# A change to a kernel

A Trainium2 kernel in raw Bass. Each change is traced through the code before it is run; then its result is given, and at the end why.

## The kernel

This version passes the check below. Parts that the changes do not touch are left out, as marked.

~~~python
import concourse.bass as bass
from concourse import mybir
from contextlib import ExitStack
import math
def perceiver_block(nc, x, ctx, mask, Wq, Wk, Wv, Wo, w_qkv, w_out, q_gain, router_w, router_b,
                    gate_up, gate_up_bias, down, down_bias, rope, out):
    f32, f32r, bf16, u8 = mybir.dt.float32, mybir.dt.float32r, mybir.dt.bfloat16, mybir.dt.uint8
    ALU, ACT, AX = mybir.AluOpType, mybir.ActivationFunctionType, mybir.AxisListType
    P = 128
    B, T, D = x.shape
    KEYS, DV = ctx.shape[1], ctx.shape[2]
    DC = D // P
    H = Wq.shape[1] // P
    G = Wk.shape[1] // P
    KB = KEYS // P
    PAIRS = B * G
    SH = 16
    SD = D // SH
    E, TWO_I = gate_up.shape[0], gate_up.shape[2]
    IC = TWO_I // 2 // P
    SCALE = 1.0 / math.sqrt(P)
    MASKED = 3.0e38
    CAUSAL = -3.0e38
    LN_EPS, UNIT_EPS = 1e-5, 1e-6
    ALPHA, LIMIT = 1.702, 7.0
    es = ExitStack()
    with es:
        at = {"next": (nc.sbuf_base + 63) // 64 * 64}
        def size(dt):
            return {f32: 4, f32r: 4, bf16: 2, u8: 1}[dt]
        def sb(name, shape, dt, over=None):
            n = size(dt)
            for s in shape[1:]:
                n *= s
            n = (n + 31) // 32 * 32
            if over is None:
                offset = at["next"]
                at["next"] += n
            else:
                offset = over["next"]
                over["next"] += n
                assert over["next"] <= over["end"], name
            return nc.alloc_sbuf_tensor_at(name, shape, dt, offset=offset)
        def region(nbytes):
            start = at["next"]
            at["next"] += nbytes
            return lambda skip=0: {"next": start + skip, "end": start + nbytes}
        def sem(name):
            return es.enter_context(nc.semaphore(name))
# ... lines 50 to 54 left out
        att_acc = sb("att_acc", [P, B, 2, D], f32)
        w_qkv_s = sb("w_qkv_s", [P, DC, 3 * D], f32)
        w_out_s = sb("w_out_s", [P, DC, D], f32)
        gain_b = sb("gain_b", [P, SH], f32)
        rope_s = sb("rope_s", [P, 2, SD], f32)
        router_wT = sb("router_wT", [P, DC, E], f32)
        router_bb = sb("router_bb", [P, E], f32)
        gu_biasT = sb("gu_biasT", [P, IC, 2, E], f32)
        down_b = sb("down_b", [E, D], f32)
        causal = sb("causal", [P, P], f32)
        lower = sb("lower", [P, E, E], f32)
        minus_half = sb("minus_half", [P, 2 * SH], f32)
        ln_st = sb("ln_st", [P, 3, B, 6], f32)
        ln_mv = sb("ln_mv", [P, 3, B, 2], f32)
        ln_ve = sb("ln_ve", [P, 3, B], f32)
        ln_rs = sb("ln_rs", [P, 3, B], f32)
        row_max = sb("row_max", [P, 2, 8], f32)
        neg_max = sb("neg_max", [P, 2, 2], f32)
        row_sum = sb("row_sum", [P, 2, 4], f32)
        head_sum = sb("head_sum", [P, 2, 2], f32)
        head_inv = sb("head_inv", [P, 2, 2], f32)
        q_pair = sb("q_pair", [P, 2 * P], f32)
        u_s = sb("u_s", [P, 2 * P], f32)
# ... lines 78 to 118 left out
        EA, DA = 3, 2
# ... lines 120 to 132 left out
        part = KB * P * 4
        def per_row(name, shape, dt, piece, skip):
            out_ = []
            for b in range(B):
                o = r_ctx((2 * piece + b) * part + skip)
                out_.append(sb(f"{name}{b}", [P] + shape, dt, o))
                assert o["next"] <= r_ctx()["next"] + (2 * piece + b + 1) * part, name
            return out_
# ... lines 141 to 143 left out
        h1 = per_row("h1", [D], f32, 0, 7168)
        sq = per_row("sq", [2 * D], f32, 1, 0)
        res = per_row("res", [D], f32, 1, 0)
        hT1 = per_row("hT1", [DC * P], f32, 1, 2048)
# ... lines 148 to 151 left out
        yT = per_row("yT", [DC * P], f32, 1, 7168)
        sm1 = per_row("sm1", [SH, P], f32, 2, 0)
        p1T = per_row("p1T", [2, 4, P], f32, 3, 0)
        x1 = per_row("x1", [D], f32, 3, 4096)
        x2 = per_row("x2", [D], f32, 3, 5120)
        hT2 = per_row("hT2", [DC, T], f32, 3, 6144)
# ... lines 158 to 160 left out
        norm_s = per_row("norm_s", [4, 2 * SH], f32, 0, 7168)
# ... lines 162 to 164 left out
        gap = per_row("gap", [4], f32, 1, 1088)
        rank = per_row("rank", [E], f32, 1, 1120)
# ... lines 167 to 169 left out
        ps = es.enter_context(nc.psum_tensor("ps", [P, 8 * 512], f32))
        def bank(k, n=512):
            return ps[:, 512 * k:512 * k + n]
# ... lines 173 to 185 left out
        u_ready, u_copied, proj_ready, proj_added = sem("u_ready"), sem("u_copied"), sem("proj_ready"), sem("proj_added")
        sums_ready, inv_ready = sem("sums_ready"), sem("inv_ready")
# ... lines 188 to 192 left out
        def engines_of(task):
            kind, n = task
            if kind == "ctx":
                return ("act", "dve")
            if kind == "wp":
                return ("act",) if n % 2 else ("dve",)
            return ("act",) if kind in on_act else ("dve",)
        def evacuated(task):
            e = engines_of(task)[-1]
            upto = prep[:prep.index(task) + 1]
            return (prep_act if e == "act" else prep_dve), sum(e in engines_of(t) for t in upto)
        n_act = sum("act" in engines_of(t) for t in prep)
        n_dve = sum("dve" in engines_of(t) for t in prep)
        def pair_loop(eng, body):
            body(0, 0)
            body(1, 1)
            with eng.Fori(1, G // 2) as two:
                body(two * 2, 2)
                body(two * 2 + 1, 3)
            for m in range(G, PAIRS + 2):
                body(m, m)
        def wait_above(eng, s, value, at_value):
            if at_value > 0:
                eng.wait_ge(s, value)
        def live(p):
            return 0 <= p < PAIRS
        def norm_count(n, b):
            return b if n == 0 else B + 2 * b + n - 1
        def norm_stats(dve, n, b, src):
            k = norm_count(n, b)
            dve.bn_stats(ln_st[:, n, b, :], src).then_inc(ln_stat, 1)
            dve.wait_ge(ln_stat, k + 1)
            dve.bn_aggr(ln_mv[:, n, b, :], ln_st[:, n, b, :]).then_inc(ln_aggr, 1)
            dve.wait_ge(ln_aggr, k + 1)
            dve.tensor_scalar(ln_ve[:, n, b:b + 1], ln_mv[:, n, b, 1:2], LN_EPS, None, ALU.add).then_inc(ln_var, 1)
        def norm_root(pool, n, b):
            k = norm_count(n, b)
            pool.wait_ge(ln_var, k + 1)
            pool.tensor_tensor(ln_rs[:, n, b:b + 1], ln_ve[:, n, b:b + 1], minus_half[:, 0:1], ALU.pow).then_inc(ln_rstd, 1)
        def norm_apply(dve, n, b, src, dst):
            k = norm_count(n, b)
            dve.wait_ge(ln_rstd, k + 1)
            dve.tensor_scalar(dst, src, ln_mv[:, n, b, 0:1], ln_rs[:, n, b:b + 1], ALU.subtract, ALU.mult).then_inc(ln_out, 1)
        s_ = {name: sem(name) for name in (
            "qkz_clear", "norm_sums", "norm_inv", "up_min", "up_ready", "qk_pe", "squares", "self_nb",
            "self_exp", "self_pT", "self_y", "pT_act", "gap", "gap_exp", "gate_min", "tanh_ready",
            "res_added", "att_sum", "x1_ready", "norm_a", "norm_gain", "normed", "rotated", "qk_final",
            "self_scores", "self_max", "pT_dve", "self_inv", "y_ready", "self_proj", "x2_ready",
            "router_ready", "lg", "top", "cmp", "before", "above", "ranked", "gap_one", "second", "gap_inv",
            "both", "gates_ready", "gatesT", "gatesT_copied", "bias_ready", "res_init", "gu_pe", "glu",
            "down_ready", "act_ready", "hT1_pe", "hT1_ready", "v_pe", "v_ready", "qkTa_ready", "qkTb_ready",
            "yT_pe", "yT_ready", "hT2_pe", "hT2_ready", "qkTa_pe", "qkTb_pe",)}.__getitem__
        A_BANK, B_BANK = 2, 3
        def run_steps(eng, step, steps):
            for name, n in steps:
                step(eng, name, n)
        SELF = ["x1", "h1", "hT1", "qk", "v", "gain", "unit", "rope", "qkTa", "qkTb", "S0", "S1", "S2", "S3",
                "T0", "T1", "Y0", "T2", "Y1", "T3", "Y2", "Y3", "y", "yT", "proj", "h2", "hT2", "router", "rank", "weigh",
                "gT", "bias"]
        SELF_0 = [(name, 0) for name in SELF]
        BESIDE = {}
        for n, step in enumerate(SELF_0):
            BESIDE[G + 2 + n // 8, n % 8] = [step]
        TAIL = [(name, 1) if isinstance(name, str) else ("expert", name) for name in (
            "x1", "h1", 0, "hT1", "qk", 1, "v", "gain", "unit", "rope", 2, "qkTa", "qkTb", "S0", 3, "S1", "S2", "S3", 4,
            "T0", "T1", "Y0", "T2", 5, "Y1", "T3", "Y2", "Y3", 6, "y", "yT", 7, "proj", "h2", "hT2", "router", 8, "rank",
            "weigh", "gT", 9, "bias", 10, 11, 12, 13, 14, 15, 16, 17)]
        def pool_step(pool, name, b):
            if name == "x1":
                pool.wait_ge(proj_added, G * (b + 1))
                pool.memset(qkz[b][:, :, :], 0.0).then_inc(s_("qkz_clear"), 1)
                norm_root(pool, 1, b)
            elif name == "qk":
                pool.wait_ge(s_("norm_sums"), b + 1)
                pool.tensor_tensor(norm_s[b][:, 2, :], norm_s[b][:, 1, :], minus_half[:, :], ALU.pow).then_inc(s_("norm_inv"), 1)
            elif name == "proj":
                norm_root(pool, 2, b)
            elif name == "expert" and b < B * E:
                pool.wait_ge(s_("up_min"), b + 1)
                pool.tensor_scalar(up_1[:, b % 2, :], up_c[:, b % 2, :], -LIMIT, 1.0, ALU.max, ALU.add).then_inc(s_("up_ready"), 1)
        def act_step(act, name, b):
            def copy_out(wait_for, dst, src, done):
                act.wait_ge(s_(wait_for), b + 1)
                act.activation(dst, src, ACT.Copy).then_inc(s_(done), 1)
            if name == "hT1":
                copy_out("hT1_pe", hT1[b][:, :], bank(A_BANK, DC * P), "hT1_ready")
            elif name == "qk":
                act.wait_ge(s_("qk_pe"), b + 1)
                act.activation(sq[b][:, :], bank(B_BANK), ACT.Square).then_inc(s_("squares"), 1)
            elif name == "v":
                copy_out("v_pe", v1[b][:, :], bank(A_BANK, D), "v_ready")
# ... lines 284 to 287 left out
            elif name[0] == "S":
                g = int(name[1])
                act.wait_ge(s_("self_nb"), 4 * b + g + 1)
                for n in range(4 * g, 4 * g + 4):
                    last = act.activation(sm1[b][:, n, :], sm1[b][:, n, :], ACT.Exp, bias=stat_s[:, b, 1, n:n + 1],
                                          accum_out=stat_s[:, b, 2, n:n + 1])
                last.then_inc(s_("self_exp"), 1)
            elif name in ("T0", "T2"):
                g = int(name[1])
                act.wait_ge(s_("self_pT"), 4 * b + g + 1)
                if g == 2:
                    act.wait_ge(s_("self_y"), 4 * b + 1)
                act.activation(p1T[b][:, 0, :, :], bank(A_BANK), ACT.Copy).then_inc(s_("pT_act"), 1)
            elif name == "yT":
                copy_out("yT_pe", yT[b][:, :], bank(A_BANK, DC * P), "yT_ready")
            elif name == "hT2":
                copy_out("hT2_pe", hT2[b][:, :, :], bank(A_BANK, DC * P), "hT2_ready")
            elif name == "rank":
                act.wait_ge(s_("gap"), b + 1)
                act.activation(gap[b][:, 1:2], gap[b][:, 0:1], ACT.Exp).then_inc(s_("gap_exp"), 1)
            elif name == "expert" and b < B * E:
                act.wait_ge(s_("gate_min"), b + 1)
                act.activation(tanh_s[:, b % 2, :], gate_s[:, b % 2, :], ACT.Tanh, scale=ALPHA / 2).then_inc(s_("tanh_ready"), 1)
            elif name == "expert" and b == B * E:
                store(act, 0)
        def store(act, b=B - 1):
            act.wait_ge(s_("res_added"), E * (b + 1))
            act.dma_start(out[b], res[b][:, :]).then_inc(out_stored, 16)
            if b == B - 1:
                act.wait_ge(out_stored, 16 * B)
        def dve_step(dve, name, b):
            if name == "x1":
                dve.wait_ge(proj_added, G * (b + 1))
                dve.tensor_tensor(y1[b][:, :], att_acc[:, b, 0, :], att_acc[:, b, 1, :], ALU.add).then_inc(s_("att_sum"), 1)
                dve.wait_ge(s_("att_sum"), b + 1)
                dve.scalar_tensor_tensor(out=x1[b][:, :], in0=y1[b][:, :], scalar=attend[:, b:b + 1], in1=xt[:, b, :],
                                         op0=ALU.mult, op1=ALU.add).then_inc(s_("x1_ready"), 1)
                dve.wait_ge(s_("x1_ready"), b + 1)
                norm_stats(dve, 1, b, x1[b][:, :])
            elif name == "h1":
                norm_apply(dve, 1, b, x1[b][:, :], h1[b][:, :])
            elif name == "qk":
                dve.wait_ge(s_("squares"), b + 1)
                dve.tensor_reduce(norm_s[b][:, 0, :], sq[b][:, :].rearrange("p (h d) -> p h d", d=SD), AX.X, ALU.add).then_inc(s_("norm_a"), 1)
                dve.wait_ge(s_("norm_a"), b + 1)
                dve.tensor_scalar(norm_s[b][:, 1, :], norm_s[b][:, 0, :], UNIT_EPS, None, ALU.add).then_inc(s_("norm_sums"), 1)
            elif name == "unit":
                dve.wait_ge(s_("norm_inv"), b + 1)
                dve.wait_ge(small_in, 16 * 6)
                dve.tensor_tensor(norm_s[b][:, 3, 0:SH], norm_s[b][:, 2, 0:SH], gain_b[:, :], ALU.mult)
                dve.tensor_copy(norm_s[b][:, 3, SH:2 * SH], norm_s[b][:, 2, SH:2 * SH]).then_inc(s_("norm_gain"), 1)
                dve.wait_ge(s_("norm_gain"), b + 1)
                dve.wait_ge(s_("qkz_clear"), b + 1)
                qk_v = bank(B_BANK).rearrange("p (w n two d) -> p w n two d", w=2, two=2, d=SD)
                rg_v = norm_s[b][:, 3, :].rearrange("p (w n two) -> p w n two", w=2, two=2)
                for w in range(2):
                    dve.tensor_tensor(even[b][:, w], qk_v[:, w, :, 0, :], rg_v[:, w, :, 0:1].broadcast_to([P, SH // 2, SD]), ALU.mult)
                    dst = qkz[b][:, 1 + w, :].rearrange("p (n two d) -> p n two d", two=2, d=SD)
                    last = dve.tensor_tensor(dst[:, :, 1, :], qk_v[:, w, :, 1, :], rg_v[:, w, :, 1:2].broadcast_to([P, SH // 2, SD]), ALU.mult)
                last.then_inc(s_("normed"), 1)
            elif name == "rope":
                dve.wait_ge(s_("normed"), b + 1)
                ev = even[b][:, :, :, :].rearrange("p w n d -> p (w n) d")
                ra = rot_a[b][:, :, :, :].rearrange("p w n d -> p (w n) d")
                rb = rot_b[b][:, :, :, :].rearrange("p w n d -> p (w n) d")
                HD = SD // 2
                dve.tensor_tensor(ra, ev, rope_s[:, 0:1, :].broadcast_to([P, SH, SD]), ALU.mult)
                dve.tensor_tensor(rb[:, :, 0:HD], ev[:, :, HD:SD], rope_s[:, 1:2, 0:HD].broadcast_to([P, SH, HD]), ALU.mult)
                dve.tensor_tensor(rb[:, :, HD:SD], ev[:, :, 0:HD], rope_s[:, 1:2, HD:SD].broadcast_to([P, SH, HD]), ALU.mult)\
                    .then_inc(s_("rotated"), 1)
                dve.wait_ge(s_("rotated"), b + 1)
                for w in range(2):
                    dst = qkz[b][:, 2 * w, :].rearrange("p (n two d) -> p n two d", two=2, d=SD)
                    last = dve.tensor_tensor(dst[:, :, 0, :], rot_a[b][:, w], rot_b[b][:, w], ALU.add)
                last.then_inc(s_("qk_final"), 1)
            elif name[0] == "S":
                g = int(name[1])
                dve.wait_ge(consts_ready, 2)
                dve.wait_ge(s_("self_scores"), 4 * b + g + 1)
                for r in range(4):
                    n = 4 * g + r
                    last = dve.tensor_tensor_reduce(sm1[b][:, n, :], bank(A_BANK + g % 2)[:, r * P:(r + 1) * P], causal[:, :],
                                                    1.0, CAUSAL, ALU.add, ALU.max, stat_s[:, b, 0, n:n + 1])
                last.then_inc(s_("self_max"), 1)
                dve.wait_ge(s_("self_max"), 4 * b + g + 1)
                dve.tensor_scalar(stat_s[:, b, 1, 4 * g:4 * g + 4], stat_s[:, b, 0, 4 * g:4 * g + 4], -1.0, None, ALU.mult)\
# ... lines 374 to 380 left out
            elif name == "y":
# ... lines 382 to 388 left out
                for c in range(2):
                    for r in range(2):
                        last = dve.tensor_tensor(o_v[:, c, :, r, :], y_v[:, c, :, r, :],
                                                 l_v[:, c, :, r:r + 1].broadcast_to([P, 4, SD]), ALU.mult)
                last.then_inc(s_("y_ready"), 1)
            elif name == "proj":
                dve.wait_ge(s_("self_proj"), b + 1)
                dve.tensor_tensor(x2[b][:, :], x1[b][:, :], bank(B_BANK, D), ALU.add).then_inc(s_("x2_ready"), 1)
                dve.wait_ge(s_("x2_ready"), b + 1)
                norm_stats(dve, 2, b, x2[b][:, :])
            elif name == "h2":
                norm_apply(dve, 2, b, x2[b][:, :], h1[b][:, :])
            elif name == "router":
                dve.wait_ge(s_("router_ready"), b + 1)
                dve.tensor_tensor(lg[b][:, :], bank(B_BANK, E), router_bb[:, :], ALU.add).then_inc(s_("lg"), 1)
                dve.wait_ge(s_("lg"), b + 1)
                dve.max(top[b][:, :], lg[b][:, :]).then_inc(s_("top"), 1)
# ... lines 406 to 409 left out
                dve.wait_ge(s_("top"), b + 1)
                dve.tensor_tensor(gap[b][:, 0:1], top[b][:, 1:2], top[b][:, 0:1], ALU.subtract).then_inc(s_("gap"), 1)
            elif name == "rank":
                dve.wait_ge(s_("cmp"), b + 1)
                dve.tensor_tensor(cmp_b[b][:, :, :], cmp_b[b][:, :, :], lower[:, :, :], ALU.mult).then_inc(s_("before"), 1)
                dve.wait_ge(s_("before"), b + 1)
                dve.tensor_tensor(cmp_a[b][:, :, :], cmp_a[b][:, :, :], cmp_b[b][:, :, :], ALU.add).then_inc(s_("above"), 1)
                dve.wait_ge(s_("above"), b + 1)
                dve.tensor_reduce(rank[b][:, :], cmp_a[b][:, :, :], AX.X, ALU.add).then_inc(s_("ranked"), 1)
            elif name == "weigh":
                dve.wait_ge(s_("gap_exp"), b + 1)
                dve.tensor_scalar(gap[b][:, 2:3], gap[b][:, 1:2], 1.0, None, ALU.add).then_inc(s_("gap_one"), 1)
                dve.wait_ge(s_("ranked"), b + 1)
                dve.tensor_scalar(pick[b][:, 0, :], rank[b][:, :], 1.0, gap[b][:, 1:2], ALU.is_equal, ALU.mult).then_inc(s_("second"), 1)
                dve.wait_ge(s_("gap_one"), b + 1)
                dve.reciprocal(gap[b][:, 3:4], gap[b][:, 2:3]).then_inc(s_("gap_inv"), 1)
                dve.wait_ge(s_("second"), b + 1)
                dve.scalar_tensor_tensor(out=pick[b][:, 1, :], in0=rank[b][:, :], scalar=0.0, in1=pick[b][:, 0, :],
                                         op0=ALU.is_equal, op1=ALU.add).then_inc(s_("both"), 1)
                dve.wait_ge(s_("gap_inv"), b + 1)
                dve.wait_ge(s_("both"), b + 1)
                dve.tensor_scalar(gates[b][:, 0, :], pick[b][:, 1, :], gap[b][:, 3:4], None, ALU.mult)
                dve.tensor_scalar(gates[b][:, 1, :], pick[b][:, 1, :], gap[b][:, 3:4], 0.5, ALU.mult, ALU.mult).then_inc(s_("gates_ready"), 1)
            elif name == "gT":
                dve.wait_ge(s_("gatesT"), b + 1)
# ... lines 435 to 470 left out
        def pe_step(pe, name, b):
# ... lines 472 to 558 left out
            elif name == "expert":
# ... lines 560 to 578 left out
                if n >= 2:
# ... lines 580 to 584 left out
                    if o >= 2:
                        pe.wait_ge(s_("res_added"), o - 1)
                    w = down_a[:, e] if e < DA else down_b_[:, e - DA]
                    for ic in range(IC):
# ... lines 589 to 593 left out
        def _(sp):
# ... lines 595 to 597 left out
            for b in range(B):
                if b == 0:
                    sp.dma_start(ctx_s[:, 0:KB, :], ctx_v[:, 0]).then_inc(ctx_in[0], 16)
                    for i in range(4):
                        w = H * P // 4
                        sp.dma_start(wq_s[:, :, i * w:(i + 1) * w],
                                     Wq.rearrange("(c p) n -> p c n", p=P)[:, :, i * w:(i + 1) * w]).then_inc(wq_in[i], 16)
                else:
                    sp.dma_start(ctx_s[:, KB:2 * KB, :], ctx_v[:, 1]).then_inc(ctx_in[1], 16)
            sp.dma_start(wv_s[:, :], Wv).then_inc(wv_in, 16)
            sp.dma_start(wo_s[:, :, :], Wo.rearrange("(h p) n -> p h n", p=P)).then_inc(wo_in, 16)
# ... lines 609 to 626 left out
        def _(pool):
            pool.memset(ident[:, :], 0.0).then_inc(pool_set, 1)
            pool.memset(minus_half[:, :], -0.5).then_inc(pool_set, 1)
            pool.memset(causal[:, :], 0.0).then_inc(pool_set, 1)
            pool.memset(lower[:, :, :], 1.0).then_inc(pool_set, 1)
# ... lines 632 to 640 left out
            def split_ctx(j):
                part = slice(4 * j, 4 * j + 4)
                pool.wait_ge(ctx_rounded, j + 1)
                pool.tensor_tensor(ctx_lo[:, part, :], ctx_s[:, part, :], ctx_hi[:, part, :].bitcast(f32), ALU.subtract)\
                    .then_inc(ctx_split, 1)
            def split_q(m, par, m_at):
                if m_at >= 2:
                    pool.wait_ge(scores_ready, 8 * (m - 1))
                wait_above(pool, q_split_ready, m, m_at)
                src = qp[:, bass.ds(m * (2 * P), 2 * P)]
                pool.tensor_copy(q_pair[:, :], src)
                pool.tensor_copy(qs_hi[:, par, :], src).then_inc(q_hi_ready, 1)
                pool.wait_ge(q_hi_ready, m + 1)
                pool.tensor_tensor(qs_lo[:, par, :], q_pair[:, :], qs_hi[:, par, :].bitcast(f32), ALU.subtract)\
                    .then_inc(q_split_ready, 1)
# ... lines 656 to 658 left out
            pool.wait_ge(s, v)
            split_q(0, 0, 0)
            split_q(1, 1, 1)
            with pool.Fori(1, G // 2) as two:
                split_q(two * 2, 0, 2)
                split_q(two * 2 + 1, 1, 3)
            for m in range(G, PAIRS):
                split_q(m, m % 2, m)
                if m == G + 3:
                    run_steps(pool, pool_step, [("x1", 0), ("qk", 0)])
                if m == G + 5:
                    run_steps(pool, pool_step, [("proj", 0)])
            run_steps(pool, pool_step, TAIL)
        @block.tensor
        def _(pe):
            pe.wait_ge(ident_ready, 1)
            for k, task in enumerate(prep):
                kind, n = task
                if k >= 8:
                    s, v = evacuated(prep[k - 8])
                    pe.wait_ge(s, v)
                bk = bank(k % 8)
                if kind in ("wkT", "wvT"):
                    pe.wait_ge(wk_in if kind == "wkT" else wv_in, 16)
                    src = wk_s if kind == "wkT" else wv_s
                    for i in range(4):
# ... lines 685 to 733 left out
            def body(m, a):
                par = a % 2
                for i in range(8):
                    if live(a):
                        b, h = a // G, i // 4
                        if i == 0:
                            pe.wait_ge(q_split_ready, m + 1)
                        wait_above(pe, scores_drained, 8 * m + i - 1, 8 * a + i - 1)
                        dst = bank(i % 2)
                        keys = slice((i % 4) * 512, (i % 4 + 1) * 512)
                        qh, ql = qs_hi[:, par, h * P:(h + 1) * P], qs_lo[:, par, h * P:(h + 1) * P]
                        pe.matmul(dst, qh, ctxT_hi[:, b, keys], start=True, stop=False)
                        pe.matmul(dst, qh, ctxT_lo[:, b, keys], start=False, stop=False)
                        mm = pe.matmul(dst, ql, ctxT_hi[:, b, keys], start=False, stop=True)
                        mm.then_inc(scores_ready, 1)
                    d = 1 if i >= 2 else 2
                    t = (i - 2) % 8
                    if live(a - d) or live(a - (1 if i >= 4 else 2)):
                        wait_above(pe, lo_ready, 8 * m + i - 11, 8 * a + i - 11)
                    if live(a - d):
                        if t % 4 == 0:
                            pe.wait_ge(exps, 4 * (m - d) + 3 + t // 4)
                        for j in range(4):
                            kb, h = 2 * t + j // 2, j % 2
                            mm = pe.transpose(bank(4 + t % 2)[:, j * P:(j + 1) * P],
                                              probs[:, (a - d) % 2, h, kb * P:(kb + 1) * P], ident[:, :])
                        mm.then_inc(pT_ready, 1)
                    d = 1 if i >= 4 else 2
                    t = (i - 4) % 8
                    if live(a - d):
                        b = (a - d) // G
                        if t == 0:
                            wait_above(pe, u_copied, m - d, a - d)
                        for j in range(2):
                            kb = 2 * t + j
                            hi, lo = pT_hi[:, t % 4, j * 2 * P:(j + 1) * 2 * P], pT_lo[:, t % 4, j * 2 * P:(j + 1) * 2 * P]
                            ch, cl = ctx_hi[:, b * KB + kb, :], ctx_lo[:, b * KB + kb, :]
                            pe.matmul(bank(6, 2 * P), ch, hi, start=(kb == 0), stop=False)
                            pe.matmul(bank(6, 2 * P), ch, lo, start=False, stop=False)
                            mm = pe.matmul(bank(6, 2 * P), cl, hi, start=False, stop=(kb == KB - 1))
                        if t == 7:
                            mm.then_inc(u_ready, 1)
                    if i == 6 and live(a - 2):
                        b = (a - 2) // G
                        pe.wait_ge(u_copied, m - 1)
                        wait_above(pe, proj_added, m - 2, a - 2)
                        for h in range(2):
                            w = wprime_v[:, bass.ds((m - 2 - G * b) * (2 * D) + h * D, D)]
                            mm = pe.matmul(bank(7)[:, h * D:(h + 1) * D], u_s[:, h * P:(h + 1) * P], w, start=True, stop=True)
                        mm.then_inc(proj_ready, 1)
                    run_steps(pe, pe_step, BESIDE.get((m, i), ()) if isinstance(m, int) else ())
            wprime_v = wprime[:, :, :].rearrange("p h n -> p (h n)")
            pair_loop(pe, body)
            run_steps(pe, pe_step, TAIL)
        @block.scalar
        def _(act):
            act.dma_start(mask_u8[:, :, :].rearrange("p b n -> p (b n)"), mask.rearrange("b n -> (b n)").partition_broadcast(P)).then_inc(mask_in, 16)
            act.dma_start(gu_bias[:, :], gate_up_bias).then_inc(small_in, 16)
            act.dma_start(router_s[:, :], router_w).then_inc(small_in, 16)
            act.dma_start(router_bb[:, :], router_b.partition_broadcast(P)).then_inc(small_in, 16)
            act.dma_start(gain_b[:, :], q_gain.partition_broadcast(P)).then_inc(small_in, 16)
            act.dma_start(rope_s[:, :, :], rope).then_inc(small_in, 16)
            act.dma_start(down_b[:, :], down_bias).then_inc(small_in, 16)
            for k, task in enumerate(prep):
# ... lines 798 to 800 left out
                if kind == "ctx":
                    if n % 4 == 0:
                        act.wait_ge(ctx_in[n // 4], 16)
                    act.activation(ctx_hi[:, 4 * n:4 * n + 4, :], ctx_s[:, 4 * n:4 * n + 4, :], ACT.Copy).then_inc(ctx_rounded, 1)
                act.wait_ge(prep_pe, k + 1)
                bk = bank(k % 8)
# ... lines 807 to 811 left out
                    o_ = qT[:, n % 2, :]
                elif kind == "wvT":
                    o_ = wvT[:, 4 * n:4 * n + 4, :].rearrange("p g c -> p (g c)")
                elif kind == "wp":
                    o_ = wprime[:, 2 * n:2 * n + 2, :].rearrange("p g c -> p (g c)")
                act.activation(o_, bk, ACT.Copy).then_inc(prep_act, 1)
            act.wait_ge(ctx_split, 8)
            def body(m, a):
                for i in range(8):
                    if i == 4 and live(a - 2):
                        act.wait_ge(u_ready, m - 1)
                        act.activation(u_s[:, :], bank(6, 2 * P), ACT.Copy).then_inc(u_copied, 1)
                    d = 1 if i >= 2 else 2
                    t = (i - 2) % 8
                    if live(a - d):
                        act.wait_ge(pT_ready, 8 * m + i - 9)
                        act.activation(pT_hi[:, t % 4, :], bank(4 + t % 2), ACT.Copy).then_inc(hi_ready, 1)
                    if i % 2 == 1:
                        d, h, half = (0, 0, (i - 5) // 2) if i >= 5 else (1, 1, (i - 1) // 2)
                        if live(a - d):
                            par, c = (a - d) % 2, 2 * h + half
                            act.wait_ge(nb_ready, 2 * (m - d) + h + 1)
                            act.activation(probs[:, par, h, half * 1024:(half + 1) * 1024],
                                           scores[:, h, half * 1024:(half + 1) * 1024], ACT.Exp,
                                           bias=neg_max[:, par, h:h + 1], scale=SCALE,
                                           accum_out=row_sum[:, par, c:c + 1]).then_inc(exps, 1)
                    run_steps(act, act_step, BESIDE.get((m, i), ()) if isinstance(m, int) else ())
            pair_loop(act, body)
            run_steps(act, act_step, TAIL)
            store(act)
        @block.vector
        def _(dve):
            dve.memset(att_acc[:, :, :, :], 0.0).then_inc(acc_clear, 1)
            dve.wait_ge(x_in, 16)
            for b in range(B):
                norm_stats(dve, 0, b, xt[:, b, :])
            for b in range(B):
                norm_apply(dve, 0, b, xt[:, b, :], h0[:, b, :])
            for k, task in enumerate(prep):
# ... lines 851 to 854 left out
                if kind == "ctx":
# ... lines 856 to 860 left out
                    if n == 3:
                        dve.wait_ge(mask_in, 16)
                        dve.tensor_scalar(mask_bias[:, :, :], mask_u8[:, :, :], 1.0, MASKED, ALU.subtract, ALU.mult).then_inc(mask_ready, 1)
                        dve.tensor_reduce(attend[:, :], mask_u8[:, :, :], AX.X, ALU.max).then_inc(mask_ready, 1)
                    continue
# ... lines 866 to 874 left out
                elif kind == "qp":
                    for b in range(B):
                        last = dve.tensor_copy(qp[:, (b * G + n) * 2 * P:(b * G + n + 1) * 2 * P].rearrange("p (h t) -> p h t", h=2),
                                               bk.rearrange("p (h b t) -> p h b t", h=2, b=B)[:, :, b, :])
                    last.then_inc(prep_dve, 1)
                    continue
                elif kind == "wp":
                    o_ = wprime[:, 2 * n:2 * n + 2, :].rearrange("p g c -> p (g c)")
                dve.tensor_copy(o_, bk).then_inc(prep_dve, 1)
            dve.wait_ge(ctx_split, 8)
            dve.wait_ge(mask_ready, 2)
            dve.wait_ge(acc_clear, 2)
            def body(m, a):
                for i in range(8):
                    d = 1 if i >= 2 else 2
                    t = (i - 2) % 8
                    if live(a):
                        dve.wait_ge(scores_ready, 8 * m + i + 1)
                        wait_above(dve, exps, 4 * m + i // 2 - 3, 4 * a + i // 2 - 3)
                        wait_above(dve, scores_drained, 8 * m + i, 8 * a + i)
                    if live(a - d):
                        dve.wait_ge(hi_ready, 8 * m + i - 9)
                        dve.tensor_tensor(pT_lo[:, t % 4, :], bank(4 + t % 2), pT_hi[:, t % 4, :].bitcast(f32),
                                          ALU.subtract).then_inc(lo_ready, 1)
                    if live(a):
                        b, h, par = a // G, i // 4, a % 2
                        keys = slice((i % 4) * 512, (i % 4 + 1) * 512)
                        dve.tensor_tensor_reduce(scores[:, h, keys], bank(i % 2), mask_bias[:, b, keys], 1.0,
                                                 row_max[:, par, i - 1:i] if i % 4 else -MASKED,
                                                 ALU.add, ALU.max, row_max[:, par, i:i + 1]).then_inc(scores_drained, 1)
                        if i % 4 == 3:
                            dve.wait_ge(scores_drained, 8 * m + i + 1)
                            dve.tensor_scalar(neg_max[:, par, h:h + 1], row_max[:, par, i:i + 1], -SCALE, None,
                                              ALU.mult).then_inc(nb_ready, 1)
                    if i == 6 and live(a - 1):
                        par = (a - 1) % 2
                        dve.wait_ge(exps, 4 * m)
                        dve.tensor_reduce(head_sum[:, par, :], row_sum[:, par, :].rearrange("p (h two) -> p h two", two=2),
                                          AX.X, ALU.add).then_inc(sums_ready, 1)
                        dve.wait_ge(sums_ready, m)
                        dve.reciprocal(head_inv[:, par, :], head_sum[:, par, :]).then_inc(inv_ready, 1)
                    if i == 7 and live(a - 2):
                        b, par = (a - 2) // G, a % 2
                        dve.wait_ge(proj_ready, m - 1)
                        wait_above(dve, proj_added, m - 2, a - 2)
                        dve.wait_ge(inv_ready, m - 1)
                        for h in range(2):
                            last = dve.scalar_tensor_tensor(out=att_acc[:, b, h, :], in0=bank(7)[:, h * D:(h + 1) * D],
                                                            scalar=head_inv[:, par, h:h + 1], in1=att_acc[:, b, h, :],
                                                            op0=ALU.mult, op1=ALU.add)
                        last.then_inc(proj_added, 1)
                    run_steps(dve, dve_step, BESIDE.get((m, i), ()) if isinstance(m, int) else ())
            pair_loop(dve, body)
            run_steps(dve, dve_step, TAIL)
_INS = ['x', 'ctx_1024', 'mask_BxS2_bf1', 'L0_xattn_Wq', 'L0_xattn_Wk', 'L0_xattn_Wv', 'L0_xattn_Wo', 'L0_attn_w_qkv',
        'L0_attn_w_out', 'L0_attn_q_gain', 'L0_ffn_router_weight', 'L0_ffn_router_bias', 'L0_ffn_gate_up_proj',
        'L0_ffn_gate_up_proj_bias', 'L0_ffn_down_proj', 'L0_ffn_down_proj_bias']
_OUTS = [((2, 128, 256), 'float32')]
def _rope_table(tokens=128, width=16, base=10000.0):
    import numpy as _np
    half = width // 2
    freq = _np.float32(base) ** (-_np.arange(half, dtype=_np.float32) / _np.float32(half))
    theta = _np.arange(tokens, dtype=_np.float32)[:, None] * freq[None, :]
    c, s = _np.cos(theta), _np.sin(theta)
    return _np.stack([_np.concatenate([c, c], 1), _np.concatenate([-s, s], 1)], 1).astype(_np.float32)
def kernel(**inputs):
# ... lines 941 to 946 left out
    for name in _INS + ['rope']:
# ... lines 948 to 951 left out
        args.append(nc.dram_tensor(f"in_{name}_dram", a.shape, _mybir.dt.from_np(a.dtype), kind="ExternalInput").ap())
    for i, (shape, dtype) in enumerate(_OUTS):
        dt = _mybir.dt.from_np(_np.dtype(dtype))
        args.append(nc.dram_tensor(f"out_{i}_dram", shape, dt, kind="ExternalOutput").ap())
# ... lines 956 to 960 left out
~~~

## The check

Each version is built for the chip and then run in the instruction-level simulator with its race detector on. The run must end, and the outputs must be finite and agree with the reference within bounds. A version can fail by a data race, a semaphore race, a deadlock, NaN or inf, wrong values, a read of memory that it has not written, or a refusal by the build. The simulator fills memory that was never written with NaN and refuses most reads of bytes that still belong to an earlier tile.

## Change 1, to the kernel above

~~~diff
--- before.py
+++ after.py
@@ -4,7 +4,7 @@
 import math
 def perceiver_block(nc, x, ctx, mask, Wq, Wk, Wv, Wo, w_qkv, w_out, q_gain, router_w, router_b,
                     gate_up, gate_up_bias, down, down_bias, rope, out):
-    f32, f32r, bf16, u8 = mybir.dt.float32, mybir.dt.float32r, mybir.dt.bfloat16, mybir.dt.uint8
+    f32, i32, f32r, bf16, u8 = mybir.dt.float32, mybir.dt.int32, mybir.dt.float32r, mybir.dt.bfloat16, mybir.dt.uint8
     ALU, ACT, AX = mybir.AluOpType, mybir.ActivationFunctionType, mybir.AxisListType
     P = 128
     B, T, D = x.shape
@@ -22,6 +22,7 @@
     MASKED = 3.0e38
     CAUSAL = -3.0e38
     LN_EPS, UNIT_EPS = 1e-5, 1e-6
+    ROOT_BITS = float(0x5F3759DF)
     ALPHA, LIMIT = 1.702, 7.0
     es = ExitStack()
     with es:
@@ -63,7 +64,7 @@
         down_b = sb("down_b", [E, D], f32)
         causal = sb("causal", [P, P], f32)
         lower = sb("lower", [P, E, E], f32)
-        minus_half = sb("minus_half", [P, 2 * SH], f32)
+        minus_half = sb("minus_half", [P, 1], f32)
         ln_st = sb("ln_st", [P, 3, B, 6], f32)
         ln_mv = sb("ln_mv", [P, 3, B, 2], f32)
         ln_ve = sb("ln_ve", [P, 3, B], f32)
@@ -234,9 +235,9 @@
             dve.wait_ge(ln_rstd, k + 1)
             dve.tensor_scalar(dst, src, ln_mv[:, n, b, 0:1], ln_rs[:, n, b:b + 1], ALU.subtract, ALU.mult).then_inc(ln_out, 1)
         s_ = {name: sem(name) for name in (
-            "qkz_clear", "norm_sums", "norm_inv", "up_min", "up_ready", "qk_pe", "squares", "self_nb",
-            "self_exp", "self_pT", "self_y", "pT_act", "gap", "gap_exp", "gate_min", "tanh_ready",
-            "res_added", "att_sum", "x1_ready", "norm_a", "norm_gain", "normed", "rotated", "qk_final",
+            "qkz_clear", "up_min", "up_ready", "qk_pe", "squares", "self_nb", "self_exp", "self_pT",
+            "self_y", "pT_act", "gap", "gap_exp", "gate_min", "tanh_ready", "res_added", "root_y", "root_u",
+            "att_sum", "x1_ready", "norm_a", "norm_sums", "norm_gain", "normed", "rotated", "qk_final",
             "self_scores", "self_max", "pT_dve", "self_inv", "y_ready", "self_proj", "x2_ready",
             "router_ready", "lg", "top", "cmp", "before", "above", "ranked", "gap_one", "second", "gap_inv",
             "both", "gates_ready", "gatesT", "gatesT_copied", "bias_ready", "res_init", "gu_pe", "glu",
@@ -246,15 +247,22 @@
         def run_steps(eng, step, steps):
             for name, n in steps:
                 step(eng, name, n)
-        SELF = ["x1", "h1", "hT1", "qk", "v", "gain", "unit", "rope", "qkTa", "qkTb", "S0", "S1", "S2", "S3",
-                "T0", "T1", "Y0", "T2", "Y1", "T3", "Y2", "Y3", "y", "yT", "proj", "h2", "hT2", "router", "rank", "weigh",
-                "gT", "bias"]
-        SELF_0 = [(name, 0) for name in SELF]
-        BESIDE = {}
-        for n, step in enumerate(SELF_0):
-            BESIDE[G + 2 + n // 8, n % 8] = [step]
+        SELF_0 = [
+            ("x1", "dve", 0), ("h1", "dve", 1), ("hT1", "pe", 2), ("hT1", "act", 3), ("qk", "pe", 4), ("qk", "act", 5),
+            ("v", "pe", 5), ("v", "act", 6), ("qk", "dve", 7), ("inv1", "dve", 8), ("inv2", "dve", 9), ("unit", "dve", 10),
+            ("rope", "dve", 11), ("qkTa", "pe", 12), ("qkTa", "act", 13), ("qkTb", "pe", 13), ("qkTb", "act", 14),
+            ("S0", "pe", 15), ("S0", "dve", 16), ("S0", "act", 17), ("S1", "pe", 17), ("S1", "dve", 18), ("S1", "act", 19),
+            ("S2", "pe", 19), ("S2", "dve", 20), ("S2", "act", 21), ("S3", "pe", 21), ("S3", "dve", 22), ("S3", "act", 23),
+            ("T0", "pe", 23), ("T0", "act", 24), ("T1", "pe", 25), ("Y0", "pe", 26), ("T1", "dve", 26), ("T2", "pe", 27),
+            ("Y1", "pe", 28), ("T2", "act", 28), ("T3", "pe", 29), ("Y2", "pe", 30), ("T3", "dve", 30), ("Y3", "pe", 31),
+            ("y", "dve", 32), ("yT", "pe", 33), ("yT", "act", 34), ("proj", "pe", 35), ("proj", "dve", 36), ("h2", "dve", 38),
+            ("hT2", "pe", 39), ("hT2", "act", 40), ("router", "pe", 41), ("router", "dve", 42), ("rank", "act", 43),
+            ("rank", "dve", 43), ("weigh", "dve", 44), ("gT", "pe", 45), ("gT", "dve", 46), ("bias", "pe", 47), ("bias", "dve", 48)]
+        def beside(eng, m, i):
+            return [(name, 0) for name, e, slot in SELF_0 if e == eng and m == G + 2 + slot // 8 and i == slot % 8] \
+                if isinstance(m, int) else []
         TAIL = [(name, 1) if isinstance(name, str) else ("expert", name) for name in (
-            "x1", "h1", 0, "hT1", "qk", 1, "v", "gain", "unit", "rope", 2, "qkTa", "qkTb", "S0", 3, "S1", "S2", "S3", 4,
+            "x1", "h1", 0, "hT1", "qk", 1, "v", "inv1", "inv2", "unit", "rope", 2, "qkTa", "qkTb", "S0", 3, "S1", "S2", "S3", 4,
             "T0", "T1", "Y0", "T2", 5, "Y1", "T3", "Y2", "Y3", 6, "y", "yT", 7, "proj", "h2", "hT2", "router", 8, "rank",
             "weigh", "gT", 9, "bias", 10, 11, 12, 13, 14, 15, 16, 17)]
         def pool_step(pool, name, b):
@@ -262,9 +270,6 @@
                 pool.wait_ge(proj_added, G * (b + 1))
                 pool.memset(qkz[b][:, :, :], 0.0).then_inc(s_("qkz_clear"), 1)
                 norm_root(pool, 1, b)
-            elif name == "qk":
-                pool.wait_ge(s_("norm_sums"), b + 1)
-                pool.tensor_tensor(norm_s[b][:, 2, :], norm_s[b][:, 1, :], minus_half[:, :], ALU.pow).then_inc(s_("norm_inv"), 1)
             elif name == "proj":
                 norm_root(pool, 2, b)
             elif name == "expert" and b < B * E:
@@ -315,6 +320,14 @@
             act.dma_start(out[b], res[b][:, :]).then_inc(out_stored, 16)
             if b == B - 1:
                 act.wait_ge(out_stored, 16 * B)
+        def newton(dve, b, k):
+            y, s, u = norm_s[b][:, 2, :], norm_s[b][:, 1, :], norm_s[b][:, 0, :]
+            dve.wait_ge(s_("root_y"), 4 * b + k + 1)
+            dve.scalar_tensor_tensor(out=u, in0=y, scalar=-0.5, in1=y, op0=ALU.mult, op1=ALU.mult).then_inc(s_("root_u"), 1)
+            dve.wait_ge(s_("root_u"), 6 * b + 2 * k + 1)
+            dve.tensor_tensor(u, u, s, ALU.mult).then_inc(s_("root_u"), 1)
+            dve.wait_ge(s_("root_u"), 6 * b + 2 * k + 2)
+            dve.scalar_tensor_tensor(out=y, in0=u, scalar=1.5, in1=y, op0=ALU.add, op1=ALU.mult).then_inc(s_("root_y"), 1)
         def dve_step(dve, name, b):
             if name == "x1":
                 dve.wait_ge(proj_added, G * (b + 1))
@@ -331,8 +344,14 @@
                 dve.tensor_reduce(norm_s[b][:, 0, :], sq[b][:, :].rearrange("p (h d) -> p h d", d=SD), AX.X, ALU.add).then_inc(s_("norm_a"), 1)
                 dve.wait_ge(s_("norm_a"), b + 1)
                 dve.tensor_scalar(norm_s[b][:, 1, :], norm_s[b][:, 0, :], UNIT_EPS, None, ALU.add).then_inc(s_("norm_sums"), 1)
+                dve.wait_ge(s_("norm_sums"), b + 1)
+                dve.tensor_scalar(norm_s[b][:, 2, :].bitcast(i32), norm_s[b][:, 1, :].bitcast(i32), -0.5, ROOT_BITS,
+                                  ALU.mult, ALU.add).then_inc(s_("root_y"), 1)
+                newton(dve, b, 0)
+            elif name in ("inv1", "inv2"):
+                newton(dve, b, int(name[3]))
             elif name == "unit":
-                dve.wait_ge(s_("norm_inv"), b + 1)
+                dve.wait_ge(s_("root_y"), 4 * (b + 1))
                 dve.wait_ge(small_in, 16 * 6)
                 dve.tensor_tensor(norm_s[b][:, 3, 0:SH], norm_s[b][:, 2, 0:SH], gain_b[:, :], ALU.mult)
                 dve.tensor_copy(norm_s[b][:, 3, SH:2 * SH], norm_s[b][:, 2, SH:2 * SH]).then_inc(s_("norm_gain"), 1)
@@ -665,8 +684,8 @@
             for m in range(G, PAIRS):
                 split_q(m, m % 2, m)
                 if m == G + 3:
-                    run_steps(pool, pool_step, [("x1", 0), ("qk", 0)])
-                if m == G + 5:
+                    run_steps(pool, pool_step, [("x1", 0)])
+                if m == G + 6:
                     run_steps(pool, pool_step, [("proj", 0)])
             run_steps(pool, pool_step, TAIL)
         @block.tensor
@@ -762,26 +781,24 @@
                     t = (i - 4) % 8
                     if live(a - d):
                         b = (a - d) // G
-                        if t == 0:
-                            wait_above(pe, u_copied, m - d, a - d)
+                        u_bank = bank(6 + (a - d) % 2, 2 * P)
                         for j in range(2):
                             kb = 2 * t + j
                             hi, lo = pT_hi[:, t % 4, j * 2 * P:(j + 1) * 2 * P], pT_lo[:, t % 4, j * 2 * P:(j + 1) * 2 * P]
                             ch, cl = ctx_hi[:, b * KB + kb, :], ctx_lo[:, b * KB + kb, :]
-                            pe.matmul(bank(6, 2 * P), ch, hi, start=(kb == 0), stop=False)
-                            pe.matmul(bank(6, 2 * P), ch, lo, start=False, stop=False)
-                            mm = pe.matmul(bank(6, 2 * P), cl, hi, start=False, stop=(kb == KB - 1))
+                            pe.matmul(u_bank, ch, hi, start=(kb == 0), stop=False)
+                            pe.matmul(u_bank, ch, lo, start=False, stop=False)
+                            mm = pe.matmul(u_bank, cl, hi, start=False, stop=(kb == KB - 1))
                         if t == 7:
                             mm.then_inc(u_ready, 1)
                     if i == 6 and live(a - 2):
                         b = (a - 2) // G
                         pe.wait_ge(u_copied, m - 1)
-                        wait_above(pe, proj_added, m - 2, a - 2)
                         for h in range(2):
                             w = wprime_v[:, bass.ds((m - 2 - G * b) * (2 * D) + h * D, D)]
-                            mm = pe.matmul(bank(7)[:, h * D:(h + 1) * D], u_s[:, h * P:(h + 1) * P], w, start=True, stop=True)
+                            mm = pe.matmul(bank(6 + a % 2)[:, h * D:(h + 1) * D], u_s[:, h * P:(h + 1) * P], w, start=True, stop=True)
                         mm.then_inc(proj_ready, 1)
-                    run_steps(pe, pe_step, BESIDE.get((m, i), ()) if isinstance(m, int) else ())
+                    run_steps(pe, pe_step, beside('pe', m, i))
             wprime_v = wprime[:, :, :].rearrange("p h n -> p (h n)")
             pair_loop(pe, body)
             run_steps(pe, pe_step, TAIL)
@@ -818,14 +835,14 @@
             act.wait_ge(ctx_split, 8)
             def body(m, a):
                 for i in range(8):
-                    if i == 4 and live(a - 2):
-                        act.wait_ge(u_ready, m - 1)
-                        act.activation(u_s[:, :], bank(6, 2 * P), ACT.Copy).then_inc(u_copied, 1)
                     d = 1 if i >= 2 else 2
                     t = (i - 2) % 8
                     if live(a - d):
                         act.wait_ge(pT_ready, 8 * m + i - 9)
                         act.activation(pT_hi[:, t % 4, :], bank(4 + t % 2), ACT.Copy).then_inc(hi_ready, 1)
+                    if i == 4 and live(a - 2):
+                        act.wait_ge(u_ready, m - 1)
+                        act.activation(u_s[:, :], bank(6 + a % 2, 2 * P), ACT.Copy).then_inc(u_copied, 1)
                     if i % 2 == 1:
                         d, h, half = (0, 0, (i - 5) // 2) if i >= 5 else (1, 1, (i - 1) // 2)
                         if live(a - d):
@@ -835,7 +852,7 @@
                                            scores[:, h, half * 1024:(half + 1) * 1024], ACT.Exp,
                                            bias=neg_max[:, par, h:h + 1], scale=SCALE,
                                            accum_out=row_sum[:, par, c:c + 1]).then_inc(exps, 1)
-                    run_steps(act, act_step, BESIDE.get((m, i), ()) if isinstance(m, int) else ())
+                    run_steps(act, act_step, beside('act', m, i))
             pair_loop(act, body)
             run_steps(act, act_step, TAIL)
             store(act)
@@ -884,10 +901,23 @@
             dve.wait_ge(ctx_split, 8)
             dve.wait_ge(mask_ready, 2)
             dve.wait_ge(acc_clear, 2)
+            def add_head(m, a, h):
+                b, par = (a - 2) // G, a % 2
+                if h == 0:
+                    dve.wait_ge(proj_ready, m - 1)
+                    wait_above(dve, proj_added, m - 2, a - 2)
+                    dve.wait_ge(inv_ready, m - 1)
+                last = dve.scalar_tensor_tensor(out=att_acc[:, b, h, :], in0=bank(6 + a % 2)[:, h * D:(h + 1) * D],
+                                                scalar=head_inv[:, par, h:h + 1], in1=att_acc[:, b, h, :],
+                                                op0=ALU.mult, op1=ALU.add)
+                if h == 1:
+                    last.then_inc(proj_added, 1)
             def body(m, a):
                 for i in range(8):
                     d = 1 if i >= 2 else 2
                     t = (i - 2) % 8
+                    if i == 7 and live(a - 2):
+                        add_head(m, a, 0)
                     if live(a):
                         dve.wait_ge(scores_ready, 8 * m + i + 1)
                         wait_above(dve, exps, 4 * m + i // 2 - 3, 4 * a + i // 2 - 3)
@@ -914,16 +944,8 @@
                         dve.wait_ge(sums_ready, m)
                         dve.reciprocal(head_inv[:, par, :], head_sum[:, par, :]).then_inc(inv_ready, 1)
                     if i == 7 and live(a - 2):
-                        b, par = (a - 2) // G, a % 2
-                        dve.wait_ge(proj_ready, m - 1)
-                        wait_above(dve, proj_added, m - 2, a - 2)
-                        dve.wait_ge(inv_ready, m - 1)
-                        for h in range(2):
-                            last = dve.scalar_tensor_tensor(out=att_acc[:, b, h, :], in0=bank(7)[:, h * D:(h + 1) * D],
-                                                            scalar=head_inv[:, par, h:h + 1], in1=att_acc[:, b, h, :],
-                                                            op0=ALU.mult, op1=ALU.add)
-                        last.then_inc(proj_added, 1)
-                    run_steps(dve, dve_step, BESIDE.get((m, i), ()) if isinstance(m, int) else ())
+                        add_head(m, a, 1)
+                    run_steps(dve, dve_step, beside('dve', m, i))
             pair_loop(dve, body)
             run_steps(dve, dve_step, TAIL)
 _INS = ['x', 'ctx_1024', 'mask_BxS2_bf1', 'L0_xattn_Wq', 'L0_xattn_Wk', 'L0_xattn_Wv', 'L0_xattn_Wo', 'L0_attn_w_qkv',
~~~

### Trace

1. The hunks in order.
   - `i32` and `ROOT_BITS` are added.
   - `minus_half` shrinks from [P, 32] to [P, 1].
   - `norm_inv` goes, and `root_y` and `root_u` come.
   - `SELF`/`BESIDE` become per-engine slots in `SELF_0`. `TAIL` gets `inv1`, `inv2` in place of `gain`.
   - Pool loses step `qk`, and its `proj` moves from `G + 5` to `G + 6`.
   - DVE gains the bit estimate and `newton`, on `norm_s` slots 0, 1 and 2.
   - PE puts u and the projection of pair p in bank 6 + p%2, and loses a `u_copied` wait and a `proj_added` wait.
   - ACT copies u from the alternating bank, after the `pT_hi` copy.
   - DVE splits the accumulation into `add_head` 0 and 1.

2. `minus_half`. The reader left is `norm_root` with `minus_half[:, 0:1]`. The pool memset of `[:, :]` fills that column, and `pool_set` still gets one increment for it. The only 32-wide reader was the removed pool step. All bytes read are written.

3. Newton semaphores, row 0. The estimate raises `root_y` to 1, and `newton(0)` waits for 1. Its first op makes `root_u` 1 (wait 6·0+0+1 = 1), its second makes 2 (wait 2), and its third makes `root_y` 2. `inv1` waits `root_y` 2 and `root_u` 3 and 4; `inv2` waits `root_y` 3 and `root_u` 5 and 6. `unit` waits 4. Row 1 starts from 4 and 6: waits 5, then 7 and 8, ending at 8 = 4·(1+1). `int(name[3])` of "inv1" is 1. All increments come from DVE in a waited chain, so each wait has one meaning.

4. Newton data. u is slot 0, which held the sums. Slot 1 is made from it and waited through `norm_sums` before u is overwritten. Slot 3 is untouched until `unit`. `norm_s` shares bytes with `h1` (both piece 0, skip 7168). PE's hT1 read of `h1` precedes PE `qk`, whose `squares` gate the first `norm_s` write. The next write of `h1` is in `h2`, later on DVE, after `unit` has finished reading. No byte is shared live.

5. Newton values. The input bits as int32 are converted to fp32, times -0.5, plus 0x5F3759DF, and converted back. The Trainium skill says the Vector engine computes in FP32 with integers exact only below 2^24. Is the rounding harmful? It costs about 64 units in 1.6e9, tiny beside the 3.4% error of the estimate itself. The inputs are positive because of `UNIT_EPS`, and the result stays positive and below 2^31. u = -0.5·y·y, then ·s, then y = (u + 1.5)·y is the correct iteration. Three rounds take 3.4% to about 1.7e-3, 5e-6, then fp32 level. The values match pow(-0.5).

6. Banks, with PE's `u_copied` wait before u gone. Pair p's u fills bank 6+p%2 from (m=p+1, i=4) to (p+2, 3). ACT copies it at (p+2, 4) after `u_ready` p+1. PE projects into the same bank at (p+2, 6) after `u_copied` m-1 = p+1, so the overwrite follows the copy. Pair p+1's u is in the other bank meanwhile.

7. What holds u of pair p+2, at (p+3, 4), behind DVE's read of pair p's projection at (p+2, 7)? PE first passes `wait_above(pe, lo_ready, 8 * m + i - 11, ...)`. At m=p+3, i=4 the value is 8p+17. The lo made at (m, i) is number 8m+i-8 when counted from 1 starting at (1, 2)=2?
   
8. That numbering needs correcting. Pair 0's first lo is at (1, 2), where `hi_ready` waits 8+2-9 = 1, so the lo at (m, i) is number 8m+i-9. Number 8p+17 is therefore the lo at (p+3, 2). DVE issues it after both `add_head` calls of (p+2, 7), and the skill calls VectorE's queue strict FIFO. For p=0: value 17, DVE (3, 2), against adds at (2, 7). For the last such case, p=13 with 16 pairs, DVE (16, 2) follows (15, 7). The bank is free each time. The Fori bodies use a=2 and 3, whose parity equals that of m.

9. First use of bank 7 is now u of pair 1 at (2, 4). Prep used all eight banks, but the lo wait implies DVE has finished prep, and that lo waited on `hi_ready` from ACT, past its prep too. At the end, bank 6 is last read by DVE at (PAIRS, 7), and PE at (PAIRS+1, 3) waits a later lo; bank 7 keeps its old last reader.

10. `u_s`: ACT rewrites it at (m, 4) after `u_ready` m-1, which PE raises at (m, 3), after its projection at (m-1, 6). The Trainium skill says MATMULs complete in program order, so the read is over.

11. Can moving waits close a cycle? DVE `add_head` at (m, 7) waits `proj_ready` m-1, from PE (m, 6). PE there needs `u_copied` from ACT (m, 4), lo (m, 4) and exps 4m from ACT (m, 3). ACT (m, 4) needs the transposes of PE (m, 4) and `u_ready` from (m, 3). None needs DVE at 7. `add_head(…, 0)` waits `proj_added` m-2, covering both halves of the previous pair; head 1 touches other columns.

12. Side slots. Per engine the order equals the old one: PE hT1 2, qk 4, v 5, qkTa 12 … T0 23, T1 25, Y0 26, T2 27, Y1 28, T3 29, Y2 30, Y3 31 … bias 47. Producers stand at the same or an earlier slot: S0 act 17 before T0 pe 23, T1 dve 26 before Y1 28, T2 act 28 after Y0 26, T3 dve 30 after Y1 28, rank act 43 after router dve 42. An equal slot is safe because ACT's main work at (m, i) needs only PE's main work there, which precedes PE's step. No printed step for any engine is missing; `gain` has no printed branch. Parts of `act_step`, `dve_step` and `pe_step` are left out, so their branches cannot all be matched.

13. Slot 48 is m=G+8, inside range(G, PAIRS+2) if G is at least 7. G is not printed; with G=8 it is m=16 of 17. Pool `proj` at G+6=14 is below 16, and waits DVE slot 36 = (G+6, 4), whose PE work needs split_q(G+6), already done. DVE `h2` at (G+6, 6) follows.

14. Weighing. The riskiest new access is u of pair p+2 overwriting the bank that DVE reads for pair p; `wait_above(pe, lo_ready, 8 * m + i - 11, 8 * a + i - 11)` closes it. The residual risk is in unseen branches and G. The forecast is a pass.

Verdict before the run: it passes the check (chance of passing: 89 in 100).

### Result

The version passed the check.

## Why change 1 passed

A near version failed with a data race:

~~~text
PsumBankConflict: PSUM bank conflict (core 0): Activation READ(ps) and the earlier PE WRITE(ps) both use PSUM bank 6, partitions 0-31, and nothing orders them: the earlier instruction is PE instruction #275 and engine Activation is only synchronized with PE instructions through #269.
Prior Instruction I-783 :  PE Matmult out=[dt.float32@ps_set+3328:[[4096, 128], [1, 256]]] in=[dt.float32r@pT_hi_83_set+256:[[2048, 128], [1, 256]], dt.float32r@ctx_lo_78_set+128:[[4096, 128], [1, 128]]] start_tensor_calc=False stop_tensor_calc=False tile_size=(128, 128) tile_position=(0, 0) 
[cut]
~~~

From that version to this one (the hunks that bear on the fault; 2 others are left out):

~~~diff
--- before.py
+++ after.py
@@ -781,7 +781,6 @@
                     t = (i - 4) % 8
                     if live(a - d):
-                        b, u_bank = (a - d) // G, bank(6)[:, (a - d) % 2 * 2 * P:((a - d) % 2 + 1) * 2 * P]
-                        if t == 0:
-                            wait_above(pe, u_copied, m - d - 1, a - d - 1)
+                        b = (a - d) // G
+                        u_bank = bank(6 + (a - d) % 2, 2 * P)
                         for j in range(2):
                             kb = 2 * t + j
@@ -796,8 +795,7 @@
                         b = (a - 2) // G
                         pe.wait_ge(u_copied, m - 1)
-                        wait_above(pe, proj_added, m - 2, a - 2)
                         for h in range(2):
                             w = wprime_v[:, bass.ds((m - 2 - G * b) * (2 * D) + h * D, D)]
-                            mm = pe.matmul(bank(7)[:, h * D:(h + 1) * D], u_s[:, h * P:(h + 1) * P], w, start=True, stop=True)
+                            mm = pe.matmul(bank(6 + a % 2)[:, h * D:(h + 1) * D], u_s[:, h * P:(h + 1) * P], w, start=True, stop=True)
                         mm.then_inc(proj_ready, 1)
                     run_steps(pe, pe_step, beside('pe', m, i))
@@ -845,5 +843,5 @@
                     if i == 4 and live(a - 2):
                         act.wait_ge(u_ready, m - 1)
-                        act.activation(u_s[:, :], bank(6)[:, a % 2 * 2 * P:(a % 2 + 1) * 2 * P], ACT.Copy).then_inc(u_copied, 1)
+                        act.activation(u_s[:, :], bank(6 + a % 2, 2 * P), ACT.Copy).then_inc(u_copied, 1)
                     if i % 2 == 1:
                         d, h, half = (0, 0, (i - 5) // 2) if i >= 5 else (1, 1, (i - 1) // 2)
@@ -910,5 +908,5 @@
                     wait_above(dve, proj_added, m - 2, a - 2)
                     dve.wait_ge(inv_ready, m - 1)
-                last = dve.scalar_tensor_tensor(out=att_acc[:, b, h, :], in0=bank(7)[:, h * D:(h + 1) * D],
+                last = dve.scalar_tensor_tensor(out=att_acc[:, b, h, :], in0=bank(6 + a % 2)[:, h * D:(h + 1) * D],
                                                 scalar=head_inv[:, par, h:h + 1], in1=att_acc[:, b, h, :],
                                                 op0=ALU.mult, op1=ALU.add)
~~~

The easiest place to break is a body's `i` = 4. PE starts the next pair's u while ACT copies the finished one, and the removed `wait_above(pe, u_copied, m - d, a - d)` used to keep them apart.

Now `u_bank = bank(6 + (a - d) % 2, 2 * P)` and ACT's `bank(6 + a % 2, 2 * P)` name different banks: at a = 2, PE writes bank 7 for pair 1 and ACT reads bank 6 for pair 0.

The near version kept both halves in bank 6. Its message names PE's output at 3328 = 6·512 + 256, the upper half, with `ctx_lo` at +128. That is block 1 of pair 1, the last of six u matmuls. ACT was synchronized only through #269, likely the last transpose, and #275 is six later. Its wait `u_copied, m - d - 1` covered only the older pair in that half. Disjoint columns do not help: the PSUM page's rule, which the message enforces, goes by bank and quadrant. The page describes a real hardware error.

Bank reuse two pairs later is closed by `wait_above(pe, lo_ready, 8 * m + i - 11, 8 * a + i - 11)`. At (p+3, 4) it demands lo 8p+17, which DVE issues at (p+3, 2), after both `add_head` calls at (p+2, 7).

The trace in hindsight. The forecast was right. Steps 6 and 8 decided it: step 6 puts the next pair's u "in the other bank meanwhile", and step 8 closes the reuse behind DVE's read.

Step 7 is false in "number 8m+i-8": the lo at (m, i) is number 8m+i-9, since (1, 2) gives 1. Step 8 itself corrects this, and the conclusion uses the corrected count.

Step 13's G = 8 and step 8's 16 pairs are assumptions, because the shape of `Wk`, which sets G, is not printed. Step 12 left branches in cut lines unmatched. For the tested shapes in the simulator, the pass settles the doubts about unseen branches, slot range and Newton accuracy.

To carry over. When a PSUM accumulator is double-buffered and its copy-out wait removed, check that the two buffers lie in different banks, not halves of one, and find the wait that holds the third use behind the first one's last reader.
